# A change to a kernel

A Trainium2 kernel in raw Bass. Each change is traced through the code before it is run; then its result is given, and at the end why.

## The inputs

The reference program's inputs, by name, type and shape:

~~~text
L0_attn_x: float32 [8, 1024, 256]
L0_attn_Wq: float32 [256, 256]
L0_attn_Wk: float32 [256, 256]
L0_attn_Wv: float32 [256, 256]
L0_attn_Wo: float32 [256, 256]
L0_attn_Wa: float32 [256, 16]
L0_attn_ba: float32 [16]
L0_attn_Wb: float32 [256, 16]
L0_attn_bb: float32 [16]
L0_attn_Wgd: float32 [256, 128]
L0_attn_Wgu: float32 [128, 256]
L0_attn_rms_w: float32 [16, 16]
L0_attn_qcw: float32 [256, 4]
L0_attn_qcb: float32 [256]
L0_attn_kcw: float32 [256, 4]
L0_attn_kcb: float32 [256]
L0_attn_vcw: float32 [256, 4]
L0_attn_vcb: float32 [256]
L0_ffn_gate_w: float32 [256, 8]
L0_ffn_w1: float32 [8, 256, 512]
L0_ffn_b1: float32 [8, 512]
L0_ffn_ln1_g: float32 [8, 512]
L0_ffn_ln1_b: float32 [8, 512]
L0_ffn_w2: float32 [8, 512, 256]
L0_ffn_b2: float32 [8, 256]
L0_ffn_ln_g: float32 [256]
L0_ffn_ln_b: float32 [256]
~~~

## The kernel

This version passes the check below. Parts that the changes do not touch are left out, as marked.

~~~python
from contextlib import ExitStack
import concourse.bass as bass
from concourse import mybir
F32 = mybir.dt.float32
F16 = mybir.dt.float16
I32 = mybir.dt.int32
ALU = mybir.AluOpType
ACT = mybir.ActivationFunctionType
AX = mybir.AxisListType.X
P = 128
B, T, D = 8, 1024, 256
H, DH = 16, 16
E, HID = 8, 512
TB = 128
NB = T // TB
KC = D // P
MC = HID // P
TAPS = 4
HALO = TAPS - 1
GRP = 3 * KC
HB = B // 2
HT = HB * TB
NG = NB * B
NTOK = NG * P
ROWS = 512
TILES = 2 * NTOK // ROWS + E - 1
SLOTS = TILES * ROWS
XW = D + 1
BIG = 32768.0
RING = 4
FRING = 8
UNITS = 2 * GRP + 2 + 2 + 4
STORED = UNITS - 2
CH = 4
NCH = TB // CH
PAIRS = CH * (CH - 1) // 2
PAIRD = PAIRS + CH
QG = 2
NQ = NCH // QG
POOL_TAPS = 3
QRING = 4
STEPS = 12
Q_UNITS = {49: 1, 50: 2, 53: 3, 58: 4, 61: 5, 62: 6, 64: 7, 66: 8, 68: 9, 70: 10, 71: 11, 76: 12, 80: 13, 82: 14, 83: 15, 84: 16,
     114: 17, 119: 18, 121: 19, 123: 20, 125: 21, 126: 22, 128: 23, 130: 24, 132: 25, 137: 26, 140: 27, 142: 28, 144: 29,
     146: 30, 147: 31, 148: 32}
Q_SCATTER = 44
Q_HALVES = {0: 45, 1: 46, 2: 48, 14: 49, 15: 50, 16: 51, 17: 52, 18: 53, 19: 54, 20: 55, 21: 56, 22: 57, 23: 58, 24: 59, 25: 61, 26:
     62, 27: 64, 40: 65, 41: 66, 42: 67, 43: 68, 44: 69, 45: 71, 46: 72, 47: 73, 48: 74, 49: 75, 50: 76, 51: 77, 52: 78, 53:
     80, 65: 81, 66: 82, 67: 83, 68: 84, 69: 85, 70: 86, 71: 87, 72: 88, 73: 89, 74: 90, 75: 91, 76: 92, 77: 93}
Q_NORM = 113
Q_TILES = {0: 95, 1: 96, 18: 97, 19: 98, 21: 99, 23: 100, 25: 101, 27: 102, 29: 103, 31: 104, 32: 105, 34: 106, 36: 107, 38: 108,
     40: 109, 42: 110, 44: 111, 45: 112, 62: 113}
Q_LAST = {0: 115, 1: 116, 3: 117, 6: 118, 8: 119, 11: 120, 13: 121, 16: 122, 18: 123, 21: 124, 23: 125, 26: 126, 28: 127, 30: 128}
LN_EPS = 1e-5
RMS_EPS = 1e-6
NORM_MIN = 1e-12
MAGIC = float(0x5F3759DF)
def bass_delta_moe(nc, x, wqkv, cw, wab, wgd, wgu, wo, gate, w1, w2, b2, rows, cols, out):
    ctx = ExitStack()
    with ctx:
        def sb(name, shape, dt=F32):
            return ctx.enter_context(nc.sbuf_tensor(name, shape, dt))
        def ps(name, shape, dt=F32):
            return ctx.enter_context(nc.psum_tensor(name, shape, dt))
        def sem(name):
            return ctx.enter_context(nc.semaphore(name))
        def dram(name, shape, dt=F32):
            return nc.dram_tensor(name, shape, dt, kind="Internal").ap()
        qkv_dram = dram("qkv_scratch", (NB, 3, B, H * DH, TB))
        ab_dram = dram("ab_scratch", (NB, 2, B, H, TB))
        o_dram = dram("o_scratch", (NB, B, H * DH, TB))
        gate_dram = dram("gate_scratch", (NB, KC, P, B * TB))
        xn_dram = dram("xn_scratch", (NG, P, D))
        xh_dram = dram("xh_scratch", (NG, P, D))
        xs_dram = dram("xs_scratch", (SLOTS, XW))
        ys_dram = dram("ys_scratch", (SLOTS, D))
        z_dram = dram("z_scratch", (NG, P, D))
        ecol_dram = dram("ecol_scratch", (E, P, 2 * MC))
        b1_dram = dram("b1_scratch", (E, HID))
        brow_dram = dram("brow_scratch", (E, 2, HID + D), F16)
# ... lines 81 to 90 left out
        WPW = KC * TAPS * 3 * D
        wp_flat = sb("wp", [P, 2 * WPW], F16)
# ... lines 93 to 99 left out
        wo_sb = sb("wo_sb", [P, KC, D])
# ... lines 101 to 104 left out
        NCOL = cols.shape[1]
# ... lines 106 to 109 left out
        ECOL = 3 * MC
# ... lines 111 to 116 left out
        x_in = row_flat[:, 0:RING * D].rearrange("p (r d) -> p r d", r=RING)
        xn_row = row_flat[:, RING * D:2 * RING * D].rearrange("p (r d) -> p r d", r=RING)
        rowpair = row_flat[:, :].rearrange("p (r a w) -> p r a w", r=RING, a=2)
        xhl = sb("xhl", [P, RING, 2 * D], F16)
# ... lines 121 to 124 left out
        xT_flat = sb("xT", [P, 2 * 2 * KC * B * (HALO + TB)], F16)
# ... lines 126 to 130 left out
        o_out = sb("o_out", [P, DH, TB])
        prod_q = sb("prod_q", [P, QRING, QG * CH * DH * DH])
        q_flat = prod_q[:, :, :].rearrange("p h x -> p (h x)")
        og_parts = q_flat[:, 0:4 * HT].rearrange("p (n c) -> p n c", n=4)
        og = wp_flat[:, 2 * KC * B * TB:4 * KC * B * TB].bitcast(F32).rearrange("p (k c) -> p k c", k=KC)
        shifted = og_parts[:, 0, :].rearrange("p (g e) -> p g e", e=E)
        expd = og_parts[:, 1, :].rearrange("p (g e) -> p g e", e=E)
        tot = og_parts[:, 2, :].rearrange("p (e g) -> p e g", e=E)
# ... lines 139 to 163 left out
        CSQ = CH * DH * DH
# ... lines 165 to 178 left out
        HG = NG // 4
# ... lines 180 to 185 left out
        XTW = 2 * 2 * KC * ROWS
# ... lines 187 to 197 left out
        act_sb = passing[:, 2 * HID:2 * HID + 2 * MC * 2 * P].rearrange("p (a m t) -> p a m t", a=2, m=MC)
        y_sb = row_flat[:, 0:4 * D].rearrange("p (u c d) -> p u c d", u=2, c=2)
        fstat = sb("fstat", [P, RING, 6])
        s_sb = xT_flat[:, 0:4 * D].bitcast(F32).rearrange("p (a d) -> p a d", a=2)
        oT_v = wp_flat[:, 0:2 * KC * B * TB].bitcast(F32).rearrange("p (g b t) -> p g b t", g=KC, b=B)
        x_ps = ps("x_ps", [P, 2, HT], F16)
        h_ps = ps("h_ps", [P, 2, HT])
# ... lines 205 to 211 left out
        def unit_ps(i):
            return h_ps[:, i, :] if i < 2 else t_ps[:, 2 * (i - 2):2 * (i - 1), :].rearrange("p a b -> p (a b)")
        xtr_ps = x_ps[:, 0, :].rearrange("p (h k t) -> p h k t", h=2, k=KC)
        so_ps = (y_ps[:, 0, :], h_ps[:, 0, 0:D])
# ... lines 216 to 222 left out
        pair_in0 pair_in1 pair_in2 pair_in3 pair_w scat0 scat1 scat2 scat3
        xe_in0 xe_in1 w1_e0 w1_e1 w2_e0 w2_e1 x_tr x_ev wt_done h_full sq_done var_done r_done t_done t_tr g_done y_full y_ev y_out0 y_out1
        fx_in0 fx_in1 fx_in2 fx_in3 fx_in4 fx_in5 fx_in6 fx_in7 ga0 ga1 ga2 ga3 ga4 ga5 ga6 ga7 fsum fneg fctr fsum2 fvar frstd z_norm fmul z_ready z_silu
        z_out0 z_out1 z_out2 z_out3
        og_in oT_in og_done s_full s_free ax_in0 ax_in1 ax_in2 ax_in3 a_mul res_done out0 out1 out2 out3""".split()
        s = {n: sem(n) for n in names}
        def ring(name, n=RING):
            return [s[f"{name}{i}"] for i in range(n)]
        x_in_s, xn_out_s, xh_out_s, stage_out_s = ring("x_in"), ring("xn_out"), ring("xh_out"), ring("stage_out")
        pair_in_s, scat_s, fx_in_s, ga_s = ring("pair_in"), ring("scat"), ring("fx_in", FRING), ring("ga", FRING)
        z_out_s, ax_in_s, out_s = ring("z_out"), ring("ax_in"), ring("out")
        w1_raw_s, w1_out_s = ring("w1_raw", 4), ring("w1_out", 2)
        xe_in_s, w1_e_s, w2_e_s, y_out_s = ring("xe_in", 2), ring("w1_e", 2), ring("w2_e", 2), ring("y_out", 2)
        N_CONST = 10
        N_IN = 9
        N_STORE = NB * STORED
        def stage_index(tau, w):
            return tau * STORED + (w if w < 2 * GRP else w - 2)
# ... lines 241 to 251 left out
        wtap_v = qg[:, :, :, :].rearrange("p n i c -> p (n i c)")[:, 0:3 * D]
        def f_in(g):
            return (x_in, xn_row)[g % FRING // RING][:, g % RING, :]
        block = ctx.enter_context(nc.Block())
        def tile_of(dram_, n):
            tau, b = n // B, n % B
            return dram_[b, tau * TB:(tau + 1) * TB, :]
        @block.sync
        def _(sp):
            sp.dma_start(cols_sb[:, :], cols).then_inc(s["w_in"], 16)
            for n in range(RING):
                sp.dma_start(x_in[:, n, :], tile_of(x, n)).then_inc(x_in_s[n], 16)
            sp.dma_start(taps_b, cw.rearrange("(o k) c -> o k c", o=1).broadcast_to([P, TAPS, 3 * D])).then_inc(s["w_in"], 16)
            sp.dma_start(wqkv_raw, wqkv.rearrange("(k p) c -> p k c", p=P)).then_inc(s["w_in"], 16)
# ... lines 266 to 268 left out
            sp.dma_start(wgu_sb[:, :], wgu).then_inc(s["w_in"], 16)
            sp.dma_start(wo_sb[:, :, :], wo.rearrange("(k p) c -> p k c", p=P)).then_inc(s["w_in"], 16)
            sp.dma_start(rows_sb[:, :, :], rows.rearrange("(o r) d -> o r d", o=1).broadcast_to([P, 2, D])).then_inc(s["w_in"], 16)
            def w1_load(e):
                for k in range(KC):
                    r = (e % 2) * KC + k
                    sp.dma_start(w1_raw[:, r, :], w1[e, k * P:(k + 1) * P, :]).then_inc(w1_raw_s[r], 16)
            def w1_store(e):
                sp.wait_ge(s["w1_split"], e + 1)
                sp.dma_start(w1_dram[e], w1_parts[:, e % 2, :, :, :].rearrange("p h k c -> p (h k c)")).then_inc(w1_out_s[e % 2], 16)
                if e + 2 < E:
                    w1_load(e + 2)
# ... lines 281 to 287 left out
            def row_step(n):
                sl = n % RING
                sp.wait_ge(s["xn_ready"], n + 1)
                if n + RING < NG:
                    sp.dma_start(x_in[:, sl, :], tile_of(x, n + RING)).then_inc(x_in_s[sl], 16)
                sp.dma_start(xn_dram[n], xn_row[:, sl, :]).then_inc(xn_out_s[sl], 16)
                sp.wait_ge(s["xlo_ready"], n + 1)
                sp.dma_start(xh_dram[n], xhl[:, sl, :].bitcast(F32)).then_inc(xh_out_s[sl], 16)
            def unit_store(tau, w):
                if 2 * GRP <= w < 2 * GRP + 2:
# ... lines 298 to 315 left out
            def stage_total(slot, upto):
                n = 0
                for i in range(slot, upto, RING):
                    w = i % STORED
                    n += 32 if 2 * GRP <= w < 2 * GRP + 2 else 16
                return n
            def load_heads(tau):
                for sl in range(RING):
                    sp.wait_ge(stage_out_s[sl], stage_total(sl, tau * STORED + 2 * GRP + 2))
                if tau >= 1:
                    sp.wait_ge(s["heads_free"], tau)
                for src, dst in ((1, 0), (0, 1), (2, 2)):
                    sp.dma_start(kqv[:, dst, :, :].rearrange("p d t -> p (d t)"),
                                 qkv_dram[tau, src].rearrange("b (h d) t -> (b h) (d t)", h=H)).then_inc(s["heads_in"], 16)
                for which, dst in ((0, decay[:, :]), (1, beta[:, :])):
                    sp.dma_start(dst, ab_dram[tau, which].rearrange("b h t -> (b h) t")).then_inc(s["heads_in"], 16)
            def store_o(tau):
                sp.wait_ge(s["o_ready"], tau + 1)
                sp.dma_start(o_dram[tau].rearrange("b (h j) t -> (b h) (j t)", h=H),
                             o_out[:, :, :].rearrange("p j t -> p (j t)")).then_inc(s["o_out"], 16)
# ... lines 336 to 372 left out
            def pair_load(g):
                sl = g % RING
                if g >= RING:
                    sp.wait_ge(scat_s[sl], g // RING * 32)
                for a in range(2):
                    sp.dma_start(rowpair[:, sl, a, 0:D], xh_dram[g]).then_inc(pair_in_s[sl], 16)
# ... lines 379 to 392 left out
            def load_rows(k):
                sl = k % 2
                if k >= 2:
                    sp.wait_ge(s["x_tr"], 2 * (k - 1))
                    sp.wait_ge(s["wt_done"], k - 1)
                sp.dma_start(x_e[:, sl, :, :], xs_dram.rearrange("(k c p) w -> k p c w", c=MC, p=P)[k]).then_inc(xe_in_s[sl], 16)
# ... lines 399 to 414 left out
            def store_y(u):
                sp.wait_ge(s["y_ev"], 2 * u + 2)
                sp.dma_start(ys_view[u], y_sb[:, u % 2, :, :]).then_inc(y_out_s[u % 2], 16)
# ... lines 418 to 439 left out
            def xn_load(g):
                if g >= FRING:
                    sp.wait_ge(s["z_silu"], g - FRING + 1)
                sp.dma_start(f_in(g), xn_dram[g]).then_inc(fx_in_s[g % FRING], 16)
            for r in range(2):
                sp.wait_ge(y_out_s[r], TILES * 16)
            for g in range(FRING):
                xn_load(g)
            for g in range(NG):
                if g == 6:
                    store_o(5)
                if g == 16:
                    load_heads(7)
                if g == 56:
                    store_o(6)
                sp.wait_ge(s["z_silu"], g + 1)
                sp.dma_start(z_dram[g], xhl[:, g % RING, :].bitcast(F32)).then_inc(z_out_s[g % RING], 16)
                if g + FRING < NG:
                    xn_load(g + FRING)
            for sl in range(RING):
                sp.wait_ge(z_out_s[sl], NG // RING * 16)
            def res_load(g):
                sl = g % RING
                if g >= RING:
                    sp.wait_ge(s["res_done"], g - RING + 1)
                sp.dma_start(x_in[:, sl, :], tile_of(x, g)).then_inc(ax_in_s[sl], 16)
                sp.dma_start(xn_row[:, sl, :], z_dram[g]).then_inc(ax_in_s[sl], 16)
            for g in range(RING):
                res_load(g)
            for tau in range(NB):
                if tau > 0:
                    sp.wait_ge(s["s_full"], tau * B)
                sp.dma_start(og[:, :, :], gate_dram[tau].rearrange("g p t -> p g t")).then_inc(s["og_in"], 16)
                if tau == NB - 1:
                    store_o(tau)
                sp.wait_ge(s["o_out"], (tau + 1) * 16)
                if tau > 0:
                    sp.wait_ge(s["og_done"], tau * 2)
                for g in range(KC):
                    sp.dma_start(oT_v[:, g, :, :], o_dram[tau].rearrange("b (g c) t -> g c b t", g=KC)[g]).then_inc(s["oT_in"], 16)
                for b in range(B):
                    n = tau * B + b
                    sp.wait_ge(s["res_done"], n + 1)
                    sp.dma_start(tile_of(out, n), xhl[:, n % RING, :].bitcast(F32)).then_inc(out_s[n % RING], 16)
                    if n + RING < NG:
                        res_load(n + RING)
            for sl in range(RING):
                sp.wait_ge(out_s[sl], NG // RING * 16)
        @block.tensor
        def _(pe):
            def split3(out_, w_hi, w_lo, x_hi, x_lo, n, of):
                parts = ((w_hi, x_hi), (w_hi, x_lo), (w_lo, x_hi))
                for i, (a_, b_) in enumerate(parts):
                    last = nc.tensor.matmul(out_, a_, b_, start=(n == 0 and i == 0), stop=(n == of - 1 and i == 2))
                return last
# ... lines 495 to 498 left out
            def transposes(n):
                sl = n % RING
                pe.wait_ge(s["xlo_ready"], n + 1)
                if n >= 1:
                    pe.wait_ge(s["tr_free"], n)
                for h in range(2):
                    for k in range(KC):
                        last = nc.tensor.transpose(xtr_ps[:, h, k, :], xhl[:, sl, h * D + k * P:h * D + (k + 1) * P], ident16[:, :])
                last.then_inc(s["tr_full"], 1)
            def xpart(tau, h, k, half):
                return xT[:, tau % 2, h, k, half * HB:(half + 1) * HB, HALO:]
            def unit(tau, w):
# ... lines 511 to 532 left out
                else:
                    half, g = (w - 2 * GRP - 4) // 2, w % 2
                    pe.wait_ge(s["gd_ready"], tau * 2 + half + 1)
                    last = nc.tensor.matmul(o_, wgu_sb[:, g * P:(g + 1) * P], gd_sb[:, half, :], start=True, stop=True)
                last.then_inc(s["u_full"], 1)
            nq = [0]
            def queries(upto):
                while nq[0] < upto:
                    q = nq[0]
                    src = prod_q[:, q % QRING, :].rearrange("p (k i x) -> p k i x", k=QG, i=DH)
                    pe.wait_ge(s["pq_full"], QG * (q + 1))
                    if q > 0:
                        pe.wait_ge(s["q_free"], q)
                    for i in range(DH):
                        last = nc.tensor.matmul(q_ps[:, 0:QG * DH * CH].rearrange("p (k x) -> p k x", k=QG), ident[:, :], src[:, :, i, :], start=i == 0, stop=i == DH - 1)
                    last.then_inc(s["q_full"], 1)
                    nq[0] = q + 1
# ... lines 550 to 576 left out
            def rows_in(k, j):
                sl = k % 2
                pe.wait_ge(xe_in_s[sl], 16 * (k // 2 + 1))
                if k == 0 and j == 0:
                    pe.wait_ge(s["tr_free"], NG)
                else:
                    pe.wait_ge(s["x_ev"], 2 * k + j)
                for h in range(2):
                    for c in range(MC):
                        last = nc.tensor.transpose(x_ps[:, h, c * P:(c + 1) * P],
                                                   x_e16[:, sl, c, h * D + j * P:h * D + (j + 1) * P], ident16[:, :])
                last.then_inc(s["x_tr"], 1)
            def hidden(u):
# ... lines 590 to 594 left out
                for c in range(2):
# ... lines 596 to 598 left out
                    for j in range(KC):
                        for i, (h, wh) in enumerate(((0, 0), (0, 1), (1, 0))):
                            nc.tensor.matmul(h_ps[:, c, :], xt_e[:, sl, j, h, r], w1_sb[:, sl, wh, j, :],
                                             start=j == 0 and i == 0, stop=False)
                    nc.tensor.matmul(h_ps[:, c, :], ones16[:, :], brow1[:, sl, :], start=False, stop=True).then_inc(s["h_full"], 1)
            def turn(u):
                if u >= 1:
                    pe.wait_ge(s["g_done"], MC * u)
                for c in range(2):
                    pe.wait_ge(s["t_done"], 2 * u + c + 1)
                    for m in range(MC):
                        last = nc.tensor.transpose(t_ps[:, m, c * P:(c + 1) * P], t_sb[:, c, m * P:(m + 1) * P], ident[:, :])
                        if c == 1:
                            last.then_inc(s["t_tr"], 1)
                        elif m == MC - 1:
                            last.then_inc(s["t_tr"], 1)
            def expert_out(u):
                k = u // 2
# ... lines 617 to 621 left out
                for c in range(2):
                    for m in range(MC):
                        if c == 0:
                            pe.wait_ge(s["g_done"], MC * u + m + 1)
                        nc.tensor.matmul(y_ps[:, c, :], act_sb[:, u % 2, m, c * P:(c + 1) * P], w2_sb[:, sl, m, :],
                                         start=m == 0, stop=False)
                    nc.tensor.matmul(y_ps[:, c, :], ones16[:, :], brow2[:, sl, :], start=False, stop=True).then_inc(s["y_full"], 1)
            queries(Q_SCATTER)
            for j in range(KC):
# ... lines 631 to 641 left out
                    rows_in(u // 2 + 1, 1)
            pe.wait_ge(s["y_ev"], 4 * TILES)
            pe.wait_ge(s["tables_done"], 1)
            queries(Q_NORM)
            for n in range(NG):
                tau, b = n // B, n % B
                if b % HB == 0:
                    pe.wait_ge(s["og_done"], tau * 2 + b // HB + 1)
                if n >= 2:
                    pe.wait_ge(s["s_free"], n - 1)
                for g in range(KC):
                    last = nc.tensor.matmul(so_ps[n % 2], og[:, g, b * P:(b + 1) * P], wo_sb[:, g, :], start=g == 0, stop=g == KC - 1)
                last.then_inc(s["s_full"], 1)
                queries(Q_LAST.get(n, 0))
        @block.scalar
        def _(act):
            A = nc.scalar.activation
            act.wait_ge(s["const_ready"], N_CONST)
            act.wait_ge(s["w_in"], N_IN * 16)
            def stats(n):
                sl = n % RING
                act.wait_ge(x_in_s[sl], (n // RING + 1) * 16)
                if n >= RING:
                    act.wait_ge(s["xn_ready"], n - RING + 1)
                A(junk[:, :], x_in[:, sl, :], ACT.Identity, accum_out=stat[:, sl, 0:1]).then_inc(s["xsum"], 1)
                act.wait_ge(s["xsum"], n + 1)
                A(stat[:, sl, 1:2], stat[:, sl, 0:1], ACT.Copy, scale=-1.0 / D).then_inc(s["xneg"], 1)
                act.wait_ge(s["xneg"], n + 1)
                A(x_in[:, sl, :], x_in[:, sl, :], ACT.Identity, bias=stat[:, sl, 1:2]).then_inc(s["xctr"], 1)
                act.wait_ge(s["xctr"], n + 1)
                A(junk[:, :], x_in[:, sl, :], ACT.Square, accum_out=stat[:, sl, 2:3]).then_inc(s["xsq"], 1)
                act.wait_ge(s["xsq"], n + 1)
                A(stat[:, sl, 3:4], stat[:, sl, 2:3], ACT.Copy, scale=1.0 / D, bias=LN_EPS).then_inc(s["xstat"], 1)
            def norm(n):
                sl = n % RING
                act.wait_ge(s["xpow"], n + 1)
                if n >= RING:
                    act.wait_ge(xn_out_s[sl], n // RING * 16)
                    act.wait_ge(xh_out_s[sl], n // RING * 16)
                    act.wait_ge(s["tr_full"], n - RING + 1)
                A(xn_row[:, sl, :], x_in[:, sl, :], ACT.Copy, scale=stat[:, sl, 4:5]).then_inc(s["xn_ready"], 1)
                act.wait_ge(s["xn_ready"], n + 1)
                A(xhl[:, sl, 0:D], xn_row[:, sl, :], ACT.Copy).then_inc(s["xhi_ready"], 1)
            def columns(n):
                tau, b = n // B, n % B
                act.wait_ge(s["tr_full"], n + 1)
                if tau >= 2 and b == 0:
                    act.wait_ge(s["u_full"], (tau - 1) * UNITS - 4)
                    act.wait_ge(s["halo_done"], tau)
                A(xT[:, tau % 2, :, :, b, HALO:].rearrange("p h k t -> p (h k) t"),
                  xtr_ps[:, :, :, :].rearrange("p h k t -> p (h k) t"), ACT.Copy).then_inc(s["tr_free"], 1)
            def unit(tau, w):
                i = tau * UNITS + w
                o_ = unit_ps(i % 4)
                act.wait_ge(s["u_full"], i + 1)
                if 2 * GRP <= w < 2 * GRP + 2:
                    half = w - 2 * GRP
                    if tau > 0:
                        act.wait_ge(s["u_full"], (tau - 1) * UNITS + 2 * GRP + 4 + 2 * half + 2)
                    ins = A(gd_sb[:, half, :], o_, ACT.Silu)
                    ins.then_inc(s["u_free"], 1)
# ... lines 703 to 714 left out
            def stage_total(slot, upto):
                n = 0
                for i in range(slot, upto, RING):
                    w = i % STORED
                    n += 32 if 2 * GRP <= w < 2 * GRP + 2 else 16
                return n
            nq = [0]
            def takes(upto):
                while nq[0] < upto:
                    q = nq[0]
                    m = q % NQ
                    act.wait_ge(s["q_full"], q + 1)
                    act.wait_ge(s["chain"], STEPS * QG * (q + 1))
                    A(oj[:, m * QG:(m + 1) * QG, :, :].rearrange("p n j c -> p (n j c)"),
                      q_ps[:, 0:QG * DH * CH], ACT.Copy).then_inc(s["q_free"], 1)
                    nq[0] = q + 1
# ... lines 731 to 782 left out
            def gelu(u):
                k = u // 2
                sl = k % 2
                if u % 2 == 0:
                    act.wait_ge(w2_e_s[sl], 48 * (k // 2 + 1))
                if u >= 2:
                    act.wait_ge(s["y_full"], 2 * (u - 1))
                for m in range(MC):
                    act.wait_ge(s["t_tr"], 5 * u + (m // 2) * 2 + 3)
                    A(act_sb[:, u % 2, m, :], t_ps[:, m, :], ACT.Gelu, bias=ecol_sb[:, sl, 1, m:m + 1],
                      scale=ecol_sb[:, sl, 0, m:m + 1]).then_inc(s["g_done"], 1)
            def out_ev(u):
                k, hf = u // 2, u % 2
                if u >= 2:
                    act.wait_ge(y_out_s[u % 2], 16 * (u // 2))
                for c in range(2):
                    act.wait_ge(s["y_full"], 2 * u + 2)
                    A(y_sb[:, u % 2, c, :], y_ps[:, c, :], ACT.Copy, scale=w_slot[:, k % 2, 2 * hf + c:2 * hf + c + 1]).then_inc(s["y_ev"], 1)
            act.wait_ge(s["zero_out"], TILES * 16)
            act.wait_ge(s["brow_out"], 16)
# ... lines 803 to 806 left out
            for sl in range(RING):
                act.wait_ge(stage_out_s[sl], stage_total(sl, NB * STORED))
            takes(Q_SCATTER)
            rows_ev(0, (0, 1))
# ... lines 811 to 821 left out
            def fstats(g):
                sl = g % RING
                st = fstat[:, sl, :]
                act.wait_ge(ga_s[g % FRING], 32 * (g // FRING + 1))
                A(junk[:, :], f_in(g), ACT.Identity, accum_out=st[:, 0:1]).then_inc(s["fsum"], 1)
                act.wait_ge(s["fsum"], g + 1)
                A(st[:, 1:2], st[:, 0:1], ACT.Copy, scale=-1.0 / D).then_inc(s["fneg"], 1)
                act.wait_ge(s["fneg"], g + 1)
                A(f_in(g), f_in(g), ACT.Identity, bias=st[:, 1:2]).then_inc(s["fctr"], 1)
                act.wait_ge(s["fctr"], g + 1)
                A(junk[:, :], f_in(g), ACT.Square, accum_out=st[:, 2:3]).then_inc(s["fsum2"], 1)
                act.wait_ge(s["fsum2"], g + 1)
                A(st[:, 3:4], st[:, 2:3], ACT.Copy, scale=1.0 / D, bias=LN_EPS).then_inc(s["fvar"], 1)
            def fscale(g):
                sl = g % RING
                act.wait_ge(s["frstd"], g + 1)
                A(f_in(g), f_in(g), ACT.Copy, scale=fstat[:, sl, 4:5]).then_inc(s["z_norm"], 1)
            def fsilu(g):
                sl = g % RING
                act.wait_ge(s["z_ready"], g + 1)
                if g >= RING:
                    act.wait_ge(z_out_s[sl], g // RING * 16)
                A(xhl[:, sl, :].bitcast(F32), f_in(g), ACT.Silu).then_inc(s["z_silu"], 1)
            for i in range(NG + 2):
                if i < NG:
                    fstats(i)
                if 1 <= i < NG + 1:
                    fscale(i - 1)
                if i >= 2:
                    fsilu(i - 2)
                takes(Q_TILES.get(i, 0))
            takes(Q_NORM)
            for n in range(NG):
                act.wait_ge(s["s_full"], n + 1)
                if n >= 2:
                    act.wait_ge(s["a_mul"], n - 1)
                A(s_sb[:, n % 2, :], so_ps[n % 2], ACT.Copy).then_inc(s["s_free"], 1)
                takes(Q_LAST.get(n, 0))
        @block.gpsimd
        def _(pool):
            G = nc.gpsimd
# ... lines 863 to 878 left out
            n = 0
            def split(hi, lo, full):
                nonlocal n
                G.tensor_copy(hi, full).then_inc(s["wsplit"], 1)
                pool.wait_ge(s["wsplit"], n + 1)
                G.tensor_tensor(lo, full, hi, ALU.subtract).then_inc(s["wsplit"], 1)
                n += 2
            def halo(tau):
                par = tau % 2
                if tau > 0:
                    pool.wait_ge(s["tr_free"], tau * B)
                if tau >= 2:
                    pool.wait_ge(s["u_full"], (tau - 1) * UNITS - 4)
                G.tensor_copy(xT[:, par, :, :, :, 0:HALO].rearrange("p h k b t -> p (h k b) t"),
                              xT[:, 1 - par, :, :, :, TB:].rearrange("p h k b t -> p (h k b) t")).then_inc(s["halo_done"], 1)
            def rstd_of(n):
                sl = n % RING
                pool.wait_ge(s["xstat"], n + 1)
                G.tensor_tensor(stat[:, sl, 4:5], stat[:, sl, 3:4], minus_half[:, 0:1], ALU.pow).then_inc(s["xpow"], 1)
            def low(n):
                sl = n % RING
                pool.wait_ge(s["xhi_ready"], n + 1)
                G.tensor_tensor(xhl[:, sl, D:2 * D], xn_row[:, sl, :], xhl[:, sl, 0:D], ALU.subtract).then_inc(s["xlo_ready"], 1)
            G.memset(xT[:, 1, :, :, :, TB:], 0.0).then_inc(s["wsplit"], 1)
            n += 1
            pool.wait_ge(s["wsplit"], n)
# ... lines 905 to 965 left out
            for q in range(4 * TILES):
                c = slice(q % 8, q % 8 + 1)
                pool.wait_ge(s["sq_done"], q + 1)
                if q >= 8:
                    pool.wait_ge(s["t_done"], q - 7)
                G.tensor_scalar(svar[:, c], ssq[:, c], 1.0 / HID, LN_EPS, ALU.mult, ALU.add).then_inc(s["var_done"], 1)
                pool.wait_ge(s["var_done"], q + 1)
                G.tensor_tensor(srstd[:, c], svar[:, c], minus_half[:, 0:1], ALU.pow).then_inc(s["r_done"], 1)
            for q in range(2):
                pool.wait_ge(y_out_s[q], TILES * 16)
            def gather(g, a):
                sl = g % FRING
                if a == 0:
                    pool.wait_ge(fx_in_s[sl], 16 * (g // FRING + 1))
                else:
                    pool.wait_ge(ga_s[sl], 32 * (g // FRING) + 16)
                G.indirect_dma_start(f_in(g), None, ys_dram, bass.IndirectOffsetOnAxis(posi[:, a, g:g + 1], 0),
                                     compute_op=ALU.add).then_inc(ga_s[sl], 16)
            def frstd(g):
                sl = g % RING
                pool.wait_ge(s["fvar"], g + 1)
                G.tensor_tensor(fstat[:, sl, 4:5], fstat[:, sl, 3:4], minus_half[:, 0:1], ALU.pow).then_inc(s["frstd"], 1)
            def affine(g):
                sl = g % RING
                pool.wait_ge(s["z_norm"], g + 1)
                G.tensor_tensor(f_in(g), f_in(g), rows_sb[:, 0, :], ALU.mult).then_inc(s["fmul"], 1)
                pool.wait_ge(s["fmul"], g + 1)
                G.tensor_tensor(f_in(g), f_in(g), rows_sb[:, 1, :], ALU.add).then_inc(s["z_ready"], 1)
            for g in range(5):
                gather(g, 0)
            for g in range(4):
                gather(g, 1)
            for i in range(NG + 1):
                if i < NG:
                    frstd(i)
                if i >= 1:
                    affine(i - 1)
                if 4 <= i + 3 < NG:
                    gather(i + 3, 1)
                if 5 <= i + 4 < NG:
                    gather(i + 4, 0)
            for n in range(NG):
                tau, b = n // B, n % B
                sl = n % RING
                if b == 0:
                    pool.wait_ge(s["og_in"], 16 * (tau + 1))
                    pool.wait_ge(s["oT_in"], 32 * (tau + 1))
                    for half in range(2):
                        r = slice(half * HT, (half + 1) * HT)
                        G.tensor_tensor(og[:, :, r], og[:, :, r],
                                        oT_v[:, :, half * HB:(half + 1) * HB, :].rearrange("p g b t -> p g (b t)"), ALU.mult).then_inc(s["og_done"], 1)
                pool.wait_ge(ax_in_s[sl], 32 * (n // RING + 1))
                pool.wait_ge(s["s_free"], n + 1)
                G.tensor_tensor(xn_row[:, sl, :], xn_row[:, sl, :], s_sb[:, n % 2, :], ALU.mult).then_inc(s["a_mul"], 1)
                pool.wait_ge(s["a_mul"], n + 1)
                if n >= RING:
                    pool.wait_ge(out_s[sl], n // RING * 16)
                G.tensor_tensor(xhl[:, sl, :].bitcast(F32), xn_row[:, sl, :], x_in[:, sl, :], ALU.add).then_inc(s["res_done"], 1)
        @block.vector
        def _(dve):
            V = nc.vector
            d = [0]
            def setup(ins):
                ins.then_inc(s["dsetup"], 1)
                d[0] += 1
                dve.wait_ge(s["dsetup"], d[0])
# ... lines 1032 to 1069 left out
            def go(ins):
                ins.then_inc(s["dgate"], 1)
                gn[0] += 1
                dve.wait_ge(s["dgate"], gn[0])
            def last_of(ap, n):
                shape = list(ap.shape) + [n]
                return ap.rearrange("p a (b o) -> p a b o", o=1).broadcast_to(shape) if len(ap.shape) == 3 else \
                    ap.rearrange("p (a o) -> p a o", o=1).broadcast_to(shape)
# ... lines 1078 to 1097 left out
            def flat(ap):
                return ap.rearrange("p a b -> p (a b)")
            def dispatch():
# ... lines 1101 to 1108 left out
                NT = NTOK // ROWS
# ... lines 1110 to 1136 left out
            def pre(ins):
                ins.then_inc(s["prepared"], 1)
                pn[0] += 1
                return pn[0]
            def pre_done(k_):
                dve.wait_ge(s["prepared"], k_)
            def sum_rows(buf, rows_, cols_, out_):
                r = rows_
                while r > 1:
                    r //= 2
                    lo = buf[:, 0:r * cols_]
                    k_ = pre(V.tensor_tensor(out_ if r == 1 else lo, lo, buf[:, r * cols_:2 * r * cols_], ALU.add))
                    pre_done(k_)
            def newton(r_, sq_, x_):
                pre_done(pre(V.tensor_scalar(r_.bitcast(I32), x_.bitcast(I32), -0.5, MAGIC, ALU.mult, ALU.add)))
                for _ in range(3):
                    pre_done(pre(V.scalar_tensor_tensor(out=sq_, in0=r_, scalar=-0.5, in1=r_, op0=ALU.mult, op1=ALU.mult)))
                    pre_done(pre(V.tensor_tensor(sq_, sq_, x_, ALU.mult)))
                    pre_done(pre(V.scalar_tensor_tensor(out=r_, in0=sq_, scalar=1.5, in1=r_, op0=ALU.add, op1=ALU.mult)))
            def bc_mid(ap, n):
                return ap.rearrange("p a (o b) -> p a o b", o=1).broadcast_to([P, ap.shape[1], n, ap.shape[2]])
# ... lines 1158 to 1209 left out
                def over_d(ap):
                    return ap.rearrange("p (o n) c -> p o n c", o=1).broadcast_to([P, DH, NCH, CH])
# ... lines 1212 to 1231 left out
            def step(ins):
                ins.then_inc(s["chain"], 1)
                cn[0] += 1
                return cn[0]
            def chain_done(k_):
                dve.wait_ge(s["chain"], k_)
            HJ = DH // 2
            CJI = [P, HJ, CH, DH]
            JIC = [P, HJ, DH, CH]
            def half(ap, h):
                n_ = ap.shape[-1] // 2
                return ap[:, h * n_:(h + 1) * n_]
# ... lines 1244 to 1250 left out
            def w_prod(n, h):
                chain_done(at_s[h])
                at_w[h] = step(V.tensor_tensor(pw[h], bc_mid(st[h], CH),
                                               wu[:, n, :, 0:DH].rearrange("p (o c) i -> p o c i", o=1).broadcast_to(CJI), ALU.mult))
            def w_sum(n, h):
                chain_done(at_w[h])
                at_v[h] = step(V.tensor_reduce(vh[h], pw[h], AX, ALU.add))
            def u_of(n, h):
                chain_done(at_v[h])
                at_u[h] = step(V.tensor_tensor(uj[:, n, h * HJ:(h + 1) * HJ, :],
                                               wu[:, n, :, DH + h * HJ:DH + (h + 1) * HJ].rearrange("p c j -> p j c"), vh[h], ALU.subtract))
            def ku_prod(n, h):
                chain_done(at_u[h])
                at_o[h] = step(V.tensor_tensor(po[h], kg[:, n, :, :].rearrange("p (o i) c -> p o i c", o=1).broadcast_to(JIC),
                                               bc_mid(uj[:, n, h * HJ:(h + 1) * HJ, :], DH), ALU.mult))
            def ku_sum(n, h):
                chain_done(at_o[h])
                at_d[h] = step(V.tensor_reduce(dl[h], po[h], AX, ALU.add))
            def next_state(n, h):
                chain_done(at_d[h])
                dve.wait_ge(s["pq_full"], at_q[0])
                at_s[h] = step(V.scalar_tensor_tensor(out=st[h], in0=st[h], scalar=gq[:, n, CH - 1:CH], in1=dl[h],
                                                      op0=ALU.mult, op1=ALU.add))
            def q_prod(tau, n):
                c = tau * NCH + n
                g, k = c // QG, c % QG
                chain_done(max(at_s[0], at_s[1]))
                if k == 0 and g >= QRING:
                    dve.wait_ge(s["q_full"], g - QRING + 1)
                dst = prod_q[:, g % QRING, k * CSQ:(k + 1) * CSQ].rearrange("p (i j c) -> p i j c", i=DH, j=DH)
                V.tensor_tensor(dst, last_of(state.rearrange("p j i -> p i j"), CH),
                                qg[:, n, :, :].rearrange("p i (o c) -> p i o c", o=1).broadcast_to([P, DH, DH, CH]),
                                ALU.mult).then_inc(s["pq_full"], 1)
                at_q[0] = c + 1
            def second_half(n, part):
                if part == 0:
                    ku_prod(n, 1)
                elif part == 1:
                    ku_sum(n, 1)
                else:
                    next_state(n, 1)
# ... lines 1292 to 1352 left out
def kernel(**inputs):
# ... lines 1354 to 1358 left out
    def by_partition(v, chunks):
        return v.reshape(chunks, P).T
# ... lines 1361 to 1377 left out
    for name, v in arrays.items():
        v = np.ascontiguousarray(v)
        maps[f"in_{name}"] = v
        args.append(nc.dram_tensor(f"in_{name}", v.shape, mybir.dt.from_np(v.dtype), kind="ExternalInput").ap())
    out = nc.dram_tensor("out_0", f["x"].shape, F32, kind="ExternalOutput").ap()
# ... lines 1383 to 1386 left out
~~~

## The check

Each version is built for the chip and then run in the instruction-level simulator with its race detector on. The run must end, and the outputs must be finite and agree with the reference within bounds. A version can fail by a data race, a semaphore race, a deadlock, NaN or inf, wrong values, a read of memory that it has not written, or a refusal by the build. The simulator fills memory that was never written with NaN and refuses most reads of bytes that still belong to an earlier tile. The race detector takes semaphore waits and drains, with what follows from them, as order. Queue order serves between TensorE's matmuls and transposes, except in the row-tile case below; on another engine it does not order a compute instruction's write after an earlier compute instruction's read, whatever the distance. It also counts as data races, when nothing orders them, two engines on one PSUM bank and 32-partition quadrant, reads included; two matmuls from different row tiles of one tiling mode into one bank and quadrant; and two Pool instructions in which different Q7 cores both read or both write the same 16 partitions, the cores being counted from each operand's start partition. A wait on an engine's compute instruction covers its earlier compute instructions. Most reads of SBUF or PSUM bytes last written under another tensor's name are refused, padding included.

## Change 1, to the kernel above

~~~diff
--- before.py
+++ after.py
@@ -47,10 +47,13 @@
 Q_HALVES = {0: 45, 1: 46, 2: 48, 14: 49, 15: 50, 16: 51, 17: 52, 18: 53, 19: 54, 20: 55, 21: 56, 22: 57, 23: 58, 24: 59, 25: 61, 26:
      62, 27: 64, 40: 65, 41: 66, 42: 67, 43: 68, 44: 69, 45: 71, 46: 72, 47: 73, 48: 74, 49: 75, 50: 76, 51: 77, 52: 78, 53:
      80, 65: 81, 66: 82, 67: 83, 68: 84, 69: 85, 70: 86, 71: 87, 72: 88, 73: 89, 74: 90, 75: 91, 76: 92, 77: 93}
-Q_NORM = 113
-Q_TILES = {0: 95, 1: 96, 18: 97, 19: 98, 21: 99, 23: 100, 25: 101, 27: 102, 29: 103, 31: 104, 32: 105, 34: 106, 36: 107, 38: 108,
-     40: 109, 42: 110, 44: 111, 45: 112, 62: 113}
-Q_LAST = {0: 115, 1: 116, 3: 117, 6: 118, 8: 119, 11: 120, 13: 121, 16: 122, 18: 123, 21: 124, 23: 125, 26: 126, 28: 127, 30: 128}
+Q_LAST = {0: 96, 12: 97, 14: 98, 15: 99, 16: 100, 18: 101, 19: 102, 21: 103, 22: 104, 23: 105, 25: 106, 26: 107, 27: 108, 29: 109,
+     30: 110, 31: 111, 32: 112, 45: 113, 46: 114, 47: 115, 49: 116, 50: 117, 51: 118, 53: 119, 54: 120, 55: 128}
+Q_TILES = {1: 96, 13: 97, 14: 98, 16: 99, 17: 100, 18: 101, 20: 102, 21: 103, 22: 104, 24: 105, 25: 106, 27: 107, 28: 108, 29: 109,
+     31: 110, 32: 111, 33: 112, 45: 113, 47: 114, 48: 115, 49: 116, 51: 117, 52: 118, 53: 119, 55: 120, 56: 121, 57: 122, 59:
+     123, 60: 124, 61: 125, 63: 126, 64: 127, 65: 128}
+G_STORE5, G_HEADS7, G_STORE6 = 4, 11, 36
+KEPT = NG - B
 LN_EPS = 1e-5
 RMS_EPS = 1e-6
 NORM_MIN = 1e-12
@@ -74,7 +77,6 @@
         xh_dram = dram("xh_scratch", (NG, P, D))
         xs_dram = dram("xs_scratch", (SLOTS, XW))
         ys_dram = dram("ys_scratch", (SLOTS, D))
-        z_dram = dram("z_scratch", (NG, P, D))
         ecol_dram = dram("ecol_scratch", (E, P, 2 * MC))
         b1_dram = dram("b1_scratch", (E, HID))
         brow_dram = dram("brow_scratch", (E, 2, HID + D), F16)
@@ -132,7 +134,7 @@
         prod_q = sb("prod_q", [P, QRING, QG * CH * DH * DH])
         q_flat = prod_q[:, :, :].rearrange("p h x -> p (h x)")
         og_parts = q_flat[:, 0:4 * HT].rearrange("p (n c) -> p n c", n=4)
-        og = wp_flat[:, 2 * KC * B * TB:4 * KC * B * TB].bitcast(F32).rearrange("p (k c) -> p k c", k=KC)
+        og = wp_flat[:, 2 * KC * B * TB:6 * KC * B * TB].bitcast(F32).rearrange("p (a k c) -> p a k c", a=2, k=KC)
         shifted = og_parts[:, 0, :].rearrange("p (g e) -> p g e", e=E)
         expd = og_parts[:, 1, :].rearrange("p (g e) -> p g e", e=E)
         tot = og_parts[:, 2, :].rearrange("p (e g) -> p e g", e=E)
@@ -198,7 +200,8 @@
         act_sb = passing[:, 2 * HID:2 * HID + 2 * MC * 2 * P].rearrange("p (a m t) -> p a m t", a=2, m=MC)
         y_sb = row_flat[:, 0:4 * D].rearrange("p (u c d) -> p u c d", u=2, c=2)
         fstat = sb("fstat", [P, RING, 6])
-        s_sb = xT_flat[:, 0:4 * D].bitcast(F32).rearrange("p (a d) -> p a d", a=2)
+        last = xT_flat[:, 0:2 * 16 * D].bitcast(F32).rearrange("p (r d) -> p r d", d=D)
+        s_sb, residual, z_kept = last[:, 0:RING, :], last[:, RING:2 * RING, :], last[:, 2 * RING:2 * RING + B, :]
         oT_v = wp_flat[:, 0:2 * KC * B * TB].bitcast(F32).rearrange("p (g b t) -> p g b t", g=KC, b=B)
         x_ps = ps("x_ps", [P, 2, HT], F16)
         h_ps = ps("h_ps", [P, 2, HT])
@@ -223,14 +226,13 @@
         pair_in0 pair_in1 pair_in2 pair_in3 pair_w scat0 scat1 scat2 scat3
         xe_in0 xe_in1 w1_e0 w1_e1 w2_e0 w2_e1 x_tr x_ev wt_done h_full sq_done var_done r_done t_done t_tr g_done y_full y_ev y_out0 y_out1
         fx_in0 fx_in1 fx_in2 fx_in3 fx_in4 fx_in5 fx_in6 fx_in7 ga0 ga1 ga2 ga3 ga4 ga5 ga6 ga7 fsum fneg fctr fsum2 fvar frstd z_norm fmul z_ready z_silu
-        z_out0 z_out1 z_out2 z_out3
         og_in oT_in og_done s_full s_free ax_in0 ax_in1 ax_in2 ax_in3 a_mul res_done out0 out1 out2 out3""".split()
         s = {n: sem(n) for n in names}
         def ring(name, n=RING):
             return [s[f"{name}{i}"] for i in range(n)]
         x_in_s, xn_out_s, xh_out_s, stage_out_s = ring("x_in"), ring("xn_out"), ring("xh_out"), ring("stage_out")
         pair_in_s, scat_s, fx_in_s, ga_s = ring("pair_in"), ring("scat"), ring("fx_in", FRING), ring("ga", FRING)
-        z_out_s, ax_in_s, out_s = ring("z_out"), ring("ax_in"), ring("out")
+        ax_in_s, out_s = ring("ax_in"), ring("out")
         w1_raw_s, w1_out_s = ring("w1_raw", 4), ring("w1_out", 2)
         xe_in_s, w1_e_s, w2_e_s, y_out_s = ring("xe_in", 2), ring("w1_e", 2), ring("w2_e", 2), ring("y_out", 2)
         N_CONST = 10
@@ -252,6 +254,10 @@
         wtap_v = qg[:, :, :, :].rearrange("p n i c -> p (n i c)")[:, 0:3 * D]
         def f_in(g):
             return (x_in, xn_row)[g % FRING // RING][:, g % RING, :]
+        def z_of(g):
+            return xhl[:, g % RING, :].bitcast(F32) if g < KEPT else z_kept[:, g - KEPT, :]
+        def residual_of(g):
+            return residual[:, g % RING, :] if g < KEPT else f_in(g)
         block = ctx.enter_context(nc.Block())
         def tile_of(dram_, n):
             tau, b = n // B, n % B
@@ -441,48 +447,58 @@
                 if g >= FRING:
                     sp.wait_ge(s["z_silu"], g - FRING + 1)
                 sp.dma_start(f_in(g), xn_dram[g]).then_inc(fx_in_s[g % FRING], 16)
+            def res_load(g):
+                if g < KEPT:
+                    if g >= RING:
+                        sp.wait_ge(s["res_done"], g - RING + 1)
+                    sp.dma_start(residual_of(g), tile_of(x, g)).then_inc(ax_in_s[g % RING], 16)
+                else:
+                    sp.wait_ge(s["z_silu"], g + 1)
+                    sp.dma_start(residual_of(g), tile_of(x, g)).then_inc(fx_in_s[g % FRING], 16)
+            def out_store(g):
+                sp.wait_ge(s["res_done"], g + 1)
+                sp.dma_start(tile_of(out, g), z_of(g)).then_inc(out_s[g % RING], 16)
+            def og_load(tau):
+                if tau >= 2:
+                    sp.wait_ge(s["s_full"], (tau - 1) * B)
+                sp.dma_start(og[:, tau % 2, :, :], gate_dram[tau].rearrange("g p t -> p g t")).then_inc(s["og_in"], 16)
+            def oT_load(tau):
+                sp.wait_ge(s["o_out"], (tau + 1) * 16)
+                sp.wait_ge(s["og_done"], tau * 2)
+                for g in range(KC):
+                    sp.dma_start(oT_v[:, g, :, :], o_dram[tau].rearrange("b (g c) t -> g c b t", g=KC)[g]).then_inc(s["oT_in"], 16)
             for r in range(2):
                 sp.wait_ge(y_out_s[r], TILES * 16)
             for g in range(FRING):
                 xn_load(g)
+            oT_load(0)
+            og_load(0)
+            for g in range(RING):
+                res_load(g)
+            og_load(1)
             for g in range(NG):
-                if g == 6:
-                    store_o(5)
-                if g == 16:
-                    load_heads(7)
-                if g == 56:
-                    store_o(6)
-                sp.wait_ge(s["z_silu"], g + 1)
-                sp.dma_start(z_dram[g], xhl[:, g % RING, :].bitcast(F32)).then_inc(z_out_s[g % RING], 16)
                 if g + FRING < NG:
                     xn_load(g + FRING)
-            for sl in range(RING):
-                sp.wait_ge(z_out_s[sl], NG // RING * 16)
-            def res_load(g):
-                sl = g % RING
-                if g >= RING:
-                    sp.wait_ge(s["res_done"], g - RING + 1)
-                sp.dma_start(x_in[:, sl, :], tile_of(x, g)).then_inc(ax_in_s[sl], 16)
-                sp.dma_start(xn_row[:, sl, :], z_dram[g]).then_inc(ax_in_s[sl], 16)
-            for g in range(RING):
-                res_load(g)
-            for tau in range(NB):
-                if tau > 0:
-                    sp.wait_ge(s["s_full"], tau * B)
-                sp.dma_start(og[:, :, :], gate_dram[tau].rearrange("g p t -> p g t")).then_inc(s["og_in"], 16)
-                if tau == NB - 1:
-                    store_o(tau)
-                sp.wait_ge(s["o_out"], (tau + 1) * 16)
-                if tau > 0:
-                    sp.wait_ge(s["og_done"], tau * 2)
-                for g in range(KC):
-                    sp.dma_start(oT_v[:, g, :, :], o_dram[tau].rearrange("b (g c) t -> g c b t", g=KC)[g]).then_inc(s["oT_in"], 16)
-                for b in range(B):
-                    n = tau * B + b
-                    sp.wait_ge(s["res_done"], n + 1)
-                    sp.dma_start(tile_of(out, n), xhl[:, n % RING, :].bitcast(F32)).then_inc(out_s[n % RING], 16)
-                    if n + RING < NG:
-                        res_load(n + RING)
+                if 3 <= g < KEPT + 3:
+                    out_store(g - 3)
+                    if g + 1 < KEPT:
+                        res_load(g + 1)
+                if g % B == HB and g // B + 1 < NB - 1:
+                    oT_load(g // B + 1)
+                if g % B == 2 and 2 <= g // B + 1 < NB:
+                    og_load(g // B + 1)
+                if g == G_STORE5:
+                    store_o(5)
+                if g == G_HEADS7:
+                    load_heads(7)
+                if g == G_STORE6:
+                    store_o(6)
+                if g >= KEPT:
+                    res_load(g)
+            store_o(NB - 1)
+            oT_load(NB - 1)
+            for g in range(KEPT, NG):
+                out_store(g)
             for sl in range(RING):
                 sp.wait_ge(out_s[sl], NG // RING * 16)
         @block.tensor
@@ -642,7 +658,6 @@
                     rows_in(u // 2 + 1, 1)
             pe.wait_ge(s["y_ev"], 4 * TILES)
             pe.wait_ge(s["tables_done"], 1)
-            queries(Q_NORM)
             for n in range(NG):
                 tau, b = n // B, n % B
                 if b % HB == 0:
@@ -650,7 +665,7 @@
                 if n >= 2:
                     pe.wait_ge(s["s_free"], n - 1)
                 for g in range(KC):
-                    last = nc.tensor.matmul(so_ps[n % 2], og[:, g, b * P:(b + 1) * P], wo_sb[:, g, :], start=g == 0, stop=g == KC - 1)
+                    last = nc.tensor.matmul(so_ps[n % 2], og[:, tau % 2, g, b * P:(b + 1) * P], wo_sb[:, g, :], start=g == 0, stop=g == KC - 1)
                 last.then_inc(s["s_full"], 1)
                 queries(Q_LAST.get(n, 0))
         @block.scalar
@@ -837,11 +852,15 @@
                 act.wait_ge(s["frstd"], g + 1)
                 A(f_in(g), f_in(g), ACT.Copy, scale=fstat[:, sl, 4:5]).then_inc(s["z_norm"], 1)
             def fsilu(g):
-                sl = g % RING
                 act.wait_ge(s["z_ready"], g + 1)
-                if g >= RING:
-                    act.wait_ge(z_out_s[sl], g // RING * 16)
-                A(xhl[:, sl, :].bitcast(F32), f_in(g), ACT.Silu).then_inc(s["z_silu"], 1)
+                if RING <= g < KEPT:
+                    act.wait_ge(out_s[g % RING], g // RING * 16)
+                A(z_of(g), f_in(g), ACT.Silu).then_inc(s["z_silu"], 1)
+            def attention_ev(n):
+                act.wait_ge(s["s_full"], n + 1)
+                if n >= RING:
+                    act.wait_ge(s["a_mul"], n - RING + 1)
+                A(s_sb[:, n % RING, :], so_ps[n % 2], ACT.Copy).then_inc(s["s_free"], 1)
             for i in range(NG + 2):
                 if i < NG:
                     fstats(i)
@@ -849,14 +868,12 @@
                     fscale(i - 1)
                 if i >= 2:
                     fsilu(i - 2)
+                if 3 <= i < KEPT + 3:
+                    attention_ev(i - 3)
                 takes(Q_TILES.get(i, 0))
-            takes(Q_NORM)
-            for n in range(NG):
-                act.wait_ge(s["s_full"], n + 1)
-                if n >= 2:
-                    act.wait_ge(s["a_mul"], n - 1)
-                A(s_sb[:, n % 2, :], so_ps[n % 2], ACT.Copy).then_inc(s["s_free"], 1)
-                takes(Q_LAST.get(n, 0))
+            takes(NB * NQ)
+            for n in range(KEPT, NG):
+                attention_ev(n)
         @block.gpsimd
         def _(pool):
             G = nc.gpsimd
@@ -991,36 +1008,45 @@
                 G.tensor_tensor(f_in(g), f_in(g), rows_sb[:, 0, :], ALU.mult).then_inc(s["fmul"], 1)
                 pool.wait_ge(s["fmul"], g + 1)
                 G.tensor_tensor(f_in(g), f_in(g), rows_sb[:, 1, :], ALU.add).then_inc(s["z_ready"], 1)
+            def gated(tau, half):
+                pool.wait_ge(s["og_in"], 16 * (tau + 1))
+                pool.wait_ge(s["oT_in"], 32 * (tau + 1))
+                r = slice(half * HT, (half + 1) * HT)
+                G.tensor_tensor(og[:, tau % 2, :, r], og[:, tau % 2, :, r],
+                                oT_v[:, :, half * HB:(half + 1) * HB, :].rearrange("p g b t -> p g (b t)"), ALU.mult).then_inc(s["og_done"], 1)
+            def product(n):
+                pool.wait_ge(s["z_silu"], n + 1)
+                pool.wait_ge(s["s_free"], n + 1)
+                G.tensor_tensor(z_of(n), z_of(n), s_sb[:, n % RING, :], ALU.mult).then_inc(s["a_mul"], 1)
+                pool.wait_ge(s["a_mul"], n + 1)
+                if n < KEPT:
+                    pool.wait_ge(ax_in_s[n % RING], 16 * (n // RING + 1))
+                else:
+                    pool.wait_ge(fx_in_s[n % FRING], 16 * (NG // FRING + 1))
+                G.tensor_tensor(z_of(n), z_of(n), residual_of(n), ALU.add).then_inc(s["res_done"], 1)
             for g in range(5):
                 gather(g, 0)
             for g in range(4):
                 gather(g, 1)
+            for half in range(2):
+                gated(0, half)
             for i in range(NG + 1):
                 if i < NG:
                     frstd(i)
+                if 4 <= i + 3 < NG:
+                    gather(i + 3, 1)
                 if i >= 1:
                     affine(i - 1)
-                if 4 <= i + 3 < NG:
-                    gather(i + 3, 1)
                 if 5 <= i + 4 < NG:
                     gather(i + 4, 0)
-            for n in range(NG):
-                tau, b = n // B, n % B
-                sl = n % RING
-                if b == 0:
-                    pool.wait_ge(s["og_in"], 16 * (tau + 1))
-                    pool.wait_ge(s["oT_in"], 32 * (tau + 1))
-                    for half in range(2):
-                        r = slice(half * HT, (half + 1) * HT)
-                        G.tensor_tensor(og[:, :, r], og[:, :, r],
-                                        oT_v[:, :, half * HB:(half + 1) * HB, :].rearrange("p g b t -> p g (b t)"), ALU.mult).then_inc(s["og_done"], 1)
-                pool.wait_ge(ax_in_s[sl], 32 * (n // RING + 1))
-                pool.wait_ge(s["s_free"], n + 1)
-                G.tensor_tensor(xn_row[:, sl, :], xn_row[:, sl, :], s_sb[:, n % 2, :], ALU.mult).then_inc(s["a_mul"], 1)
-                pool.wait_ge(s["a_mul"], n + 1)
-                if n >= RING:
-                    pool.wait_ge(out_s[sl], n // RING * 16)
-                G.tensor_tensor(xhl[:, sl, :].bitcast(F32), xn_row[:, sl, :], x_in[:, sl, :], ALU.add).then_inc(s["res_done"], 1)
+                if i % HB == HB - 1 and B <= i + 1 < KEPT:
+                    gated((i + 1) // B, (i + 1) // HB % 2)
+                if 4 <= i < KEPT + 4:
+                    product(i - 4)
+            for half in range(2):
+                gated(NB - 1, half)
+            for n in range(KEPT, NG):
+                product(n)
         @block.vector
         def _(dve):
             V = nc.vector
~~~

### Trace

1. The diff, in order.
- Tables: `Q_NORM` goes. `Q_LAST` and `Q_TILES` get new counts up to 128. `G_STORE5`, `G_HEADS7`, `G_STORE6` and `KEPT = 56` are new.
- `z_dram` and `z_out0..3` go.
- `og` doubles to two slots in `wp_flat[4096:12288]`.
- `last` carves `xT_flat[0:8192]` into `s_sb` (4 rows), `residual` (4) and `z_kept` (8).
- `z_of` and `residual_of` are new names.
- SP: the final phase merges into the `g` loop. `out_s`, `ax_in_s`, `fx_in_s`, `og_in`, `oT_in` and `o_out` are touched.
- PE: `queries(Q_NORM)` goes, and `og` is indexed by `tau % 2`.
- ACT: `fsilu` waits on `out_s`. `attention_ev(i - 3)` joins the loop ahead of `takes`.
- Pool: `gated` and `product` join the loop, and `gather(i + 3, 1)` moves ahead of `affine`.

2. Do the new views fit? `wp_flat` holds 2·WPW = 2·2·4·3·256 = 12288 fp16, and `og` ends at 6·2·8·128 = 12288. `xT_flat` holds 2·2·2·8·131 = 8384, and `last` takes 8192, which is 4096 fp32 or 16 rows of 256. Rows 0-3, 4-7 and 8-15 are disjoint. Both views fit.

3. Who writes them before the first read? `s_sb` is written by `attention_ev`, `residual` by `res_load`, `z_kept` by `fsilu`, and `og` by `og_load`. Each is read under the same base tensor. SP issues the first loads after `sp.wait_ge(y_out_s[r], TILES * 16)`, which follows the expert matmuls. The lines placing the expert buffers are left out. The printed reads and writes have writers.

4. Are the `z_of` slots reused safely? `fsilu(4)` waits `out_s[0] >= 16`, the completion of `out_store(0)`. SP issues that store at g=3 after `res_done >= 1`. At g=30, `xn_load(38)` needs `z_silu >= 31`. That needs `fsilu(30)` and `out_store(26)`, issued at g=29. The chain closes one trip behind.

5. `residual`: `res_load(g + 1)` waits `res_done >= g - 2`, the product that last read that slot. For g >= 56, `res_load` writes `f_in(g)` after `z_silu >= g + 1`. `fx_in_s` then reaches 8·16 + 16 = 144, and `product` waits 16·(8+1) = 144. These counts agree.

6. `oT_load(tau)` runs at g = 8·tau − 4 and waits `og_done >= 2·tau`, met by `gated(tau-1,1)` at Pool trip 8·tau − 5. `gated(tau,0)` comes at trip 8·tau − 1. Trips 7, 11, 15 up to 51 give tau 1 to 6, and tau 7 runs after the loop. `og_load(2)` at g=10 waits `s_full >= 8`, so slot 0 has been read by then. No half is missed.

7. `og_in`: can different increments meet one wait? SP issues `og_load(0)`, four `res_load` calls without waits, then `og_load(1)`, also without a wait. Both increment `og_in` by 16. `gated(0, half)` waits `og_in >= 16`. The Trainium skill's DMA page says two DMAs in flight sharing a semaphore can fill each other's count, and that completion is not FIFO per issuing engine. Nothing printed orders the first completion before the second issue. This is a possible semaphore race. It depends on both loads being in flight, or on how the detector treats two transfers from one queue.

8. PSUM: `so_ps[n % 2]` is rewritten after `s_free >= n - 1`, which covers the ACT read of tile n−2. `s_sb` has four slots, with `a_mul >= n - 3` before reuse. Both orders close.

9. The two query tables now run against each other in coupled loops. Can PE issue query q before ACT blocks on it? PE at tile n first waits `s_free >= n - 1`, and only afterwards runs `queries(Q_LAST.get(n, 0))`. ACT at trip i runs `attention_ev(i - 3)`, then `takes(Q_TILES.get(i, 0))`. `attention_ev(m)` raises `s_free` to m+1. So PE tile n needs `attention_ev(n-2)`, which is ACT trip n+1. A count that PE issues after tile n must not be taken by ACT before trip n+1.

10. First trips. 96 is issued after n=0, which has no `s_free` wait, and taken at i=1. 97 is issued after n=12, which needs `s_free >= 11` from `attention_ev(10)` at i=13. ACT does that before its `takes(97)` at i=13. Both proceed.

11. Next entry. `Q_LAST` has `14: 98` and nothing at 13, while `Q_TILES` has `14: 98`.
- ACT at i=14 runs `attention_ev(11)`, leaving `s_free` at 12. It then enters `takes(98)` with q = 97 and waits `q_full >= 98`.
- PE runs n=13, whose wait is `s_free >= 12`, and that is met. `Q_LAST.get(13, 0)` is 0, so no query is issued.
- PE at n=14 waits `s_free >= 13`, which only `attention_ev(12)` supplies, at ACT trip 15.
- ACT cannot leave trip 14 until PE issues query 97 (the 98th), which comes after tile 14.

12. Does another line break that cycle? `q_full` rises only in `queries`, and the only remaining calls on PE are `queries(Q_LAST.get(n, 0))`. `s_free` rises only in `attention_ev`. `nq` on PE stands at 97, because the call after n=12 passed 97 and the one after n=13 issued nothing. DVE being ahead does not help, since the two waits name only PE and ACT. No other increment exists, so the cycle holds on every schedule.

13. Other entries. 99 (15 and 16) and 100 (16 and 17) meet the rule. 101 is issued after n=18 and taken at i=18, which breaks it again. 102 is issued after n=19 and taken at i=20, which is fine. 113 is issued after n=45 and taken at i=45, which breaks it too. The fault is not confined to one entry.

14. SP and Pool at the stall: Pool `product(12)` waits on `s_free >= 13`. SP later stops on `res_done`. Neither of them releases PE or ACT.

15. Weighing. The views, ring counts, residual slots and gating order close. Two faults remain: the shared `og_in` count at the start of the phase, which comes earlier in time but depends on how the two transfers are treated, and the PE/ACT cycle at tile 14 and trip 14, which is certain on every schedule. The forecast is that the run stops with PE waiting on `s_free` and ACT waiting on `q_full`. A semaphore race on `og_in` is the main alternative.

Verdict before the run: it deadlocks (chance of passing: 3 in 100).

### Result

The version failed with a semaphore race.

~~~text
SemaphoreRace: Pool (I-21202) waits for semaphore $228 og_in >= 16, which can be met by SP (I-2734) (incremented it to 16) and also by SP (I-2739) (incremented it to 32): on hardware the wait may pass after either.
~~~

## Trying a fix

Step 7 found it: `og_load(0)` and `og_load(1)` are the increments to 16 and 32 that meet Pool's `og_in >= 16`. Tile 1's load must follow that wait. Steps 11 and 13 also hold: nine `Q_LAST` entries name the same trip as `Q_TILES` and need an earlier tile.

~~~diff
--- before.py
+++ after.py
@@ -48,6 +48,6 @@
      62, 27: 64, 40: 65, 41: 66, 42: 67, 43: 68, 44: 69, 45: 71, 46: 72, 47: 73, 48: 74, 49: 75, 50: 76, 51: 77, 52: 78, 53:
      80, 65: 81, 66: 82, 67: 83, 68: 84, 69: 85, 70: 86, 71: 87, 72: 88, 73: 89, 74: 90, 75: 91, 76: 92, 77: 93}
-Q_LAST = {0: 96, 12: 97, 14: 98, 15: 99, 16: 100, 18: 101, 19: 102, 21: 103, 22: 104, 23: 105, 25: 106, 26: 107, 27: 108, 29: 109,
-     30: 110, 31: 111, 32: 112, 45: 113, 46: 114, 47: 115, 49: 116, 50: 117, 51: 118, 53: 119, 54: 120, 55: 128}
+Q_LAST = {0: 96, 12: 97, 13: 98, 15: 99, 16: 100, 17: 101, 19: 102, 20: 103, 21: 104, 23: 105, 24: 106, 26: 107, 27: 108, 28: 109,
+     30: 110, 31: 111, 32: 112, 44: 113, 46: 114, 47: 115, 48: 116, 50: 117, 51: 118, 52: 119, 54: 120, 55: 128}
 Q_TILES = {1: 96, 13: 97, 14: 98, 16: 99, 17: 100, 18: 101, 20: 102, 21: 103, 22: 104, 24: 105, 25: 106, 27: 107, 28: 108, 29: 109,
      31: 110, 32: 111, 33: 112, 45: 113, 47: 114, 48: 115, 49: 116, 51: 117, 52: 118, 53: 119, 55: 120, 56: 121, 57: 122, 59:
@@ -476,5 +476,4 @@
             for g in range(RING):
                 res_load(g)
-            og_load(1)
             for g in range(NG):
                 if g + FRING < NG:
@@ -486,5 +485,5 @@
                 if g % B == HB and g // B + 1 < NB - 1:
                     oT_load(g // B + 1)
-                if g % B == 2 and 2 <= g // B + 1 < NB:
+                if g % B == 2 and g // B + 1 < NB:
                     og_load(g // B + 1)
                 if g == G_STORE5:
~~~

At g=2, SP has passed `z_silu >= 3`, which follows `affine(2)` on Pool and so both waits of `gated(0, half)`. Tile 1's load is still issued well before Pool trip 7 needs it. Every shared query count is now issued at least one tile before its ACT trip, which removes the cycle. The moved queries may wait on DVE, but ACT would wait there too. The left-out DVE waits and buffer placements remain the main risk. Chance of passing: 77 in 100.

The patched version passed the check.

The run confirms that the patched order passes; it was not run on a chip. The gate load for `tau` 1, which the try calls tile 1's, now follows the waits on the load for `tau` 0, which cures the race. That load gives up its place before the SP loop. "Tile 1's load must follow that wait" is too strong: a semaphore per `og` slot would also do, and so would an SP wait for `og_in >= 16` before `og_load(1)`, since an increment ordered after those that a wait counts is safe too. The table changes were not tested alone, so the cycle is not proven by a run.

## Why change 1 failed

The deciding rule stands in the Trainium skill's DMA page: completion is not FIFO per issuing engine, and two DMAs in flight on one semaphore can fill each other's count. On a chip, Pool could therefore multiply gate values that have not landed, so a chip run could be harmed too (not run). In the earlier kernel, a load for tau > 0 first waited `s_full >= tau * B`, which follows the previous gate wait.

The trace in hindsight. Step 7 had the exact pair. Step 15 went wrong: it ranked the race below the cycle because the race "depends on how the two transfers are treated". The DMA page cited in step 7 settles that, since a shared queue does not order the completion of two DMAs and no wait stands between these two. The wait in `gated(0, half)` also stands before Pool's loop, long before tile 14, so it is met first.

The cycle of steps 11 and 12 holds by the printed lines, but no run showed it, since the race stopped the first one. The patched version lacks it: query count 98 is issued after tile 13 and taken at trip 14, and tile 13 needs only `s_free >= 12`, which `attention_ev(11)` supplies earlier in that trip.

Step 14 names the wrong waits, though it is right that neither engine would release PE or ACT. Pool reaches `product(12)` only in trip 16. It would stop in trip 15 at `frstd(15)`, which waits for `fvar >= 16`. SP would not stop on `res_done` either: at g=13 `xn_load(21)` waits for `z_silu >= 14`, which only `fsilu(13)` in ACT trip 15 supplies. Step 6 has a slip for tau 1: `gated(0, 1)` runs before Pool's loop, not in trip 3.

To carry over. When a buffer gains a second slot and its next load is issued early, check that no wait on the shared DMA semaphore can be met by the other load. Rank such a race by where its wait first runs, ahead of a cycle that lies later.
